# A change to a kernel

A Trainium2 kernel in Tile for eight cores. Each change is traced through the code before it is run; then its result is given, and at the end why.

## The kernel

This version passes the check below. Lines that stand in the diff are not repeated here, as marked.

~~~python
import concourse.bass as bass
from concourse import mybir
from concourse.masks import make_identity
from concourse.libnrt import (
    PhysicalAddress,
    get_dma_mask_from_physical,
    logical_to_physical_core_id,
    TRN2_NUM_CORES_PER_NODE as NODE,
)
from concourse.kernels.custom_comms.operand import DstId, remote_transfer
AF = mybir.ActivationFunctionType
ALU = mybir.AluOpType
f32 = mybir.dt.float32
bf = mybir.dt.bfloat16
POOL = mybir.EngineType.Pool
P = 128
L = 512
NS = 16
TC = 256
NCH = L // TC
NB = TC // P
GRP = 4
def input_shard_spec():
    return {
        "x": (("core_a", "core_b"), None, None),
        "ctx_1024": (("core_a", "core_b"), None, None),
        "L0_xattn_dt_proj_w": ("hbm", None),
        "L0_xattn_dt_proj_b": ("hbm",),
        "L0_xattn_A_log": ("hbm", None),
        "L0_xattn_D": ("hbm",),
    }
def _engines(src, dst, want, taken=0):
    free = get_dma_mask_from_physical(src, dst) & ~taken
    es = [e for e in range(16) if free >> e & 1][:want]
    assert len(es) == want
    return sum(1 << e for e in es)
def kernel(tc, ins, outs):
    nc = tc.nc
    out = outs[0]
    x, ctx = ins["x"], ins["ctx_1024"]
    V, S, G, T = nc.vector, nc.scalar, nc.gpsimd, nc.tensor
    groups = [list(range(8))]
    pid = nc.sync.partition_id()
    par = pid % 2
    own = par * 256
    oth = 256 - own
    pidall = pid
    from contextlib import ExitStack
    with ExitStack() as es:
# ... lines 50 to 65 stand in the diff
        make_identity(nc, ident[:])
        xs = []
        for a in range(4):
            xs_ = cst.tile([P, 4 + L], bf, name=f"xs{a}")
            G.memset(xs_[:, 0:4], 0.0)
            xs.append(xs_)
        mhalf = cst.tile([P, 1], f32, name="mhalf")
        G.memset(mhalf[:], -0.5)
        W = ins["L0_xattn_in_proj_w"]
        CW = ins["L0_xattn_conv_w"]
        CB = ins["L0_xattn_conv_b"]
        XP = ins["L0_xattn_x_proj_w"]
        junk = cst.tile([P, 2], f32, name="junk")
        S.activation(out=junk[:], in_=wz[:, 0:2], func=AF.Exp)
        pids = nc.scalar.partition_id()
        pars = pids % 2
        owns = pars * 256
        oths = 256 - owns
        cws, cbs = [], []
        for i, o in enumerate((owns, oths)):
            cw = cst.tile([P, 2, 4], bf, name=f"cw{i}")
            nc.scalar.dma_start(out=cw[:], in_=CW[bass.ds(o, 256), :].rearrange("(a p) k -> p a k", p=P))
            cws.append(cw)
        ctxT = cst.tile([P, 2, L], bf, name="ctxT")
        nc.sync.dma_start_transpose(out=ctxT[:], in_=ctx[0])
        WTs = []
        for i, o in enumerate((own, oth)):
            w_ = cst.tile([P, 2, 256], bf, name=f"WT{i}")
            nc.sync.dma_start_transpose(out=w_[:], in_=W[bass.ds(o, 256), :])
            WTs.append(w_)
        gts = cst.tile([P, 2], bf, name="gts")
        dtw = cst.tile([P, 2, 16], bf, name="dtw")
        nc.gpsimd.dma_start(out=dtw[:], in_=ins["L0_xattn_dt_proj_w"][:].rearrange("(a p) r -> p a r", p=P))
        alog = cst.tile([P, 2, NS], bf, name="alog")
        nc.gpsimd.dma_start(out=alog[:], in_=ins["L0_xattn_A_log"][:].rearrange("(a p) n -> p a n", p=P))
        dtb = cst.tile([P, 2], bf, name="dtb")
        nc.gpsimd.dma_start(out=dtb[:], in_=ins["L0_xattn_dt_proj_b"][:].rearrange("(a p) -> p a", p=P))
        dsk = cst.tile([P, 2], bf, name="dsk")
        nc.gpsimd.dma_start(out=dsk[:], in_=ins["L0_xattn_D"][:].rearrange("(a p) -> p a", p=P))
        for i, o in enumerate((own, oth)):
            cb = cst.tile([P, 2], bf, name=f"cb{i}")
            nc.sync.dma_start(out=cb[:], in_=CB[bass.ds(o, 256)].rearrange("(a p) -> p a", p=P))
            cbs.append(cb)
        xp = cst.tile([48, 2, 256], bf, name="xp")
        for i, o in enumerate((own, oth)):
            nc.sync.dma_start(out=xp[:, i, :], in_=XP[:, bass.ds(o, 256)])
        xz = cst.tile([P, 2, 512], bf, name="xz")
        nc.sync.dma_start(out=gts[:, 0:1], in_=ins["g_xattn"][:].unsqueeze(0).to_broadcast([P, 1]))
# ... lines 114 to 120 stand in the diff
        warmup(10)
        aexp = cst.tile([P, 2, NS], f32, name="aexp")
        S.activation(out=aexp[:], in_=alog[:], func=AF.Exp)
        nA = cst.tile([P, 2, NS], f32, name="nA")
        S.activation(out=junk[:], in_=wz[:, 0:2], func=AF.Silu)
        nc.scalar.dma_start(out=xz[:], in_=x[0, bass.ds(owns, 256), :].rearrange("(a p) l -> p a l", p=P))
        cdg = []
        for a in range(4):
            cd_ = cst.tile([P, 4, P], bf, name=f"cdg{a}")
            eng = V if a < 2 else G
            eng.tensor_tensor(
                out=cd_[:],
                in0=ident[:].unsqueeze(1).to_broadcast([P, 4, P]),
                in1=cws[a // 2][:, a % 2, :].unsqueeze(2).to_broadcast([P, 4, P]),
                op=ALU.mult,
            )
            cdg.append(cd_)
        cbf = cst.tile([P, 4], f32, name="cbf")
        for i in range(2):
            G.tensor_copy(out=cbf[:, 2 * i : 2 * i + 2], in_=cbs[i][:])
        dtbf = cst.tile([P, 2], f32, name="dtbf")
        G.tensor_copy(out=dtbf[:], in_=dtb[:])
        G.tensor_scalar(out=nA[:], in0=aexp[:], scalar1=-1.0, scalar2=None, op0=ALU.mult)
        ddiag = cst.tile([P, 2, P], bf, name="ddiag")
        G.tensor_tensor(
            out=ddiag[:],
            in0=ident[:].unsqueeze(1).to_broadcast([P, 2, P]),
# ... lines 148 to 153 stand in the diff
            pw = ftile([16, 256], bf)
            for a in range(2):
                T.transpose(pw[:, a * P : (a + 1) * P], dtw[:, a, :], ident[:])
            V.tensor_copy(out=dtwT[:], in_=pw[:])
            px = ftile([P, 4, 48], bf)
            for a in range(4):
                T.transpose(px[:, a, :], xp[:, a // 2, (a % 2) * P : (a % 2 + 1) * P], ident[0:48, 0:48])
            V.tensor_copy(out=xpT[:], in_=px[:])
# ... lines 162 to 168 stand in the diff
        def ln_stats(src, tagn):
            st = wk.tile([P, 6], f32, name="st", tag=tagn + "s")
            V.bn_stats(out=st[:], in_=src)
            mv = wk.tile([P, 2], f32, name="mv", tag=tagn + "m")
            V.bn_aggr(out=mv[:], in_=st[:])
            ve = wk.tile([P, 1], f32, name="ve", tag=tagn + "e")
            V.tensor_scalar(out=ve[:], in0=mv[:, 1:2], scalar1=1e-5, scalar2=None, op0=ALU.add)
            rs = wk.tile([P, 1], f32, name="rs", tag=tagn + "r")
            G.tensor_tensor(out=rs[:], in0=ve[:], in1=mhalf[:], op=ALU.pow)
            nb = wk.tile([P, 1], f32, name="nb", tag=tagn + "n")
            V.scalar_tensor_tensor(out=nb[:], in0=mv[:, 0:1], scalar=-1.0, in1=rs[:], op0=ALU.mult, op1=ALU.mult)
            return rs, nb, mv
        u = [cst.tile([P, L], bf, name=f"u{a}") for a in range(4)]
        def in_proj(a):
            pp = ftile([P, L])
            for k in range(2):
# ... lines 185 to 199 stand in the diff
            for a in range(2):
                st = wk.tile([P, 6], f32, name="zs")
                V.bn_stats(out=st[:], in_=xz[:, a, :])
                zst[a] = [st]
            for a in range(2):
                mv = wk.tile([P, 2], f32, name="zm")
                V.bn_aggr(out=mv[:], in_=zst[a][0][:])
                zst[a].append(mv)
            for a in range(2):
                ve = wk.tile([P, 1], f32, name="ze")
                V.tensor_scalar(out=ve[:], in0=zst[a][1][:, 1:2], scalar1=1e-5, scalar2=None, op0=ALU.add)
                rs = wk.tile([P, 1], f32, name="zr")
                G.tensor_tensor(out=rs[:], in0=ve[:], in1=mhalf[:], op=ALU.pow)
                zst[a].append(rs)
        def zstat_b():
            for a in range(2):
                nb = wk.tile([P, 1], f32, name="zn")
                V.scalar_tensor_tensor(out=nb[:], in0=zst[a][1][:, 0:1], scalar=-1.0, in1=zst[a][2][:], op0=ALU.mult, op1=ALU.mult)
                zst[a] = (zst[a][2], nb, None)
        def zsilu(a):
            rs, nb, _ = zst[a]
            S.activation(out=sz[:, a, :], in_=xz[:, a, :], func=AF.Silu, scale=rs[:, 0:1], bias=nb[:, 0:1])
        in_proj(0)
        in_proj(1)
        conv(0)
        in_proj(2)
        wtrans()
        zstat_a()
        conv(1)
        in_proj(3)
        wprod(0)
        wprod(1)
        zstat_b()
        zsilu(0)
        conv(2)
        proj(0)
        zsilu(1)
        conv(3)
        proj(1)
        proj(2)
        proj(3)
        S.activation(out=tg[:], in_=gts[:], func=AF.Tanh)
        for k in range(4):
            T.matmul(pC[:], xpT[:, k, 32:48], u[k][:], start=(k == 0), stop=(k == 3))
        delta = [cst.tile([P, L], f32, name=f"delta{a}") for a in range(2)]
# ... lines 245 to 251 stand in the diff
        nc.sync.dma_start(out=cd[:], in_=cs[:])
        Cb = [[cst.tile([P, GRP, TC], bf, name=f"Cb{c}{g}") for g in range(NS // GRP)] for c in range(NCH)]
        def cload(c, g):
            nc.sync.dma_start(
                out=Cb[c][g][:],
                in_=cd[g * GRP : (g + 1) * GRP, c * TC : (c + 1) * TC].unsqueeze(0).to_broadcast([P, GRP, TC]),
            )
        for g in range(NS // GRP):
            cload(0, g)
        bt = cst.tile([P, L // P, NS, 2], bf, name="bt")
        pB = ftile([P, L // P, NS])
        for tb in range(L // P):
            for k in range(4):
# ... lines 265 to 272 stand in the diff
                op=ALU.mult,
# ... lines 274 to 279 stand in the diff
            for tb in range(L // P):
                T.transpose(pq[:, tb, :], du[a][:, tb * P : (tb + 1) * P], ident[:])
            (V.tensor_copy if a == 0 else S.copy)(out=duT[a][:], in_=pq[:])
        mk_du(0)
        nc.sync.dma_start_transpose(out=wdT[:, :, 0:1024], in_=ins["L0_ffn_wd"][:].rearrange("e b d -> (e b) d"))
        nc.sync.dma_start_transpose(out=wdT[:, :, 1024:1152], in_=ins["L0_ffn_ws_d"][:])
        nc.sync.dma_start_transpose(out=wuT[:, :, 0:4096], in_=ins["L0_ffn_wu"][:].rearrange("e d b -> (e d) b"))
        nc.sync.dma_start_transpose(out=wuT[:, :, 4096:4608], in_=ins["L0_ffn_ws_u"][:])
        for g in range(NS // GRP):
            cload(1, g)
        xr = cst.tile([P, NCH, 512], bf, name="xr")
        nc.sync.dma_start(
            out=xr[:],
# ... lines 293 to 332 stand in the diff
                    tb = c * NB + j
                    T.matmul(
                        py[:, j, a * P : (a + 1) * P],
                        u[a][:, tb * P : (tb + 1) * P],
                        ddiag[:, a, :],
                        start=(a == 0 and j == 0),
# ... lines 339 to 390 stand in the diff
                out=hcs[c, a, g][:, i0 : i0 + n, :],
                in0=hs[c, a, g][:, i0 : i0 + n, :],
                in1=Cb[c][g][:, i0 : i0 + n, :],
                op=ALU.mult,
            )
        def reduce(k, i0=0, n=GRP):
            c, a, g = units[k]
            fin = a == 1 and g == NS // GRP - 1
            for i in range(i0, i0 + n):
                for j in range(NB):
                    T.matmul(
                        pys[c][:, j, a * P : (a + 1) * P],
                        hcs[c, a, g][:, i, j * P : (j + 1) * P],
                        ident[:],
                        start=False,
                        stop=(fin and i == GRP - 1 and j == NB - 1),
                    )
        def gate_y(c):
            yg = wk.tile([P, NB, 256], bf, name="yg")
            V.tensor_tensor(out=yg[:], in0=pys[c][:], in1=szT[:, c * NB : (c + 1) * NB, :], op=ALU.mult)
            return yg
        def exchange(c, yg):
            rx, sem = rxs[c], cc.sems[c]
            if True:
                for arm in tc.SwitchCoreId([POOL], n=4 * NODE):
                    me = arm.logical % 8
                    first = arm.logical - me
                    base = me - me % 2
                    tr, taken = [], 0
                    for j in range(2):
                        ph = logical_to_physical_core_id(first + base + j, arm.node_id_4, trn_type="TRN2")
                        pa = PhysicalAddress.from_phys(ph)
                        m = _engines(arm.pa.phys, ph, 8, taken)
                        taken |= m
                        tr.append(
                            remote_transfer(
                                dst_ids=[DstId(rid=pa.rid, pnc=pa.pnc)],
                                dma_engine_mask=m,
                                remote_sem=sem.sem,
                                src=yg[:, j, :],
                                dst=rx[:, (me % 2) * 256 : (me % 2 + 1) * 256],
                            )
                        )
                    cc.remote_dma_fused(tr)
# ... lines 435 to 450 stand in the diff
                st = wk.tile([P, 6], f32, name="fs")
                V.bn_stats(out=st[:], in_=f.x2[:])
                f.mv = wk.tile([P, 2], f32, name="fm")
                V.bn_aggr(out=f.mv[:], in_=st[:])
                ve = wk.tile([P, 1], f32, name="fe")
# ... lines 456 to 470 stand in the diff
                f.xn = wk.tile([P, 512], bf, name="xn")
                w = 256 if f.tail else 512
                S.activation(out=f.xn[:, 0:w], in_=f.x2[:, 0:w], func=AF.Identity, scale=f.rs[:, 0:1], bias=nb[:, 0:1])
                if f.tail:
                    V.tensor_scalar(out=f.xn[:, 256:512], in0=f.x2[:, 256:512], scalar1=f.rs[:, 0:1], scalar2=nb[:, 0:1], op0=ALU.mult, op1=ALU.add)
            def normT(f):
                pT = ftile([P, 4, P], bf)
                for k in range(4):
                    T.transpose(pT[:, k, :], f.xn[:, k * P : (k + 1) * P], ident[:])
                f.xnT = [wk.tile([P, 2, P], bf, name=f"xnT{q}") for q in range(2)]
                for q in range(2):
                    if f.tail and q == 1:
# ... lines 483 to 499 stand in the diff
                V.tensor_scalar(out=f.tnh[:], in0=f.tnh[:], scalar1=1.0, scalar2=0.5, op0=ALU.add, op1=ALU.mult)
# ... lines 501 to 508 stand in the diff
                if not f.tail:
                    f.bias(g)
                for i, e in enumerate(range(g * 4, min(g * 4 + 4, 9))):
                    for k in range(4):
                        T.matmul(
                            f.ph[g][:, i, :],
                            wdT[:, k, e * P : (e + 1) * P],
                            f.xnT[k // 2][:, k % 2, :],
                            start=False,
                            stop=(k == 3 and e in (3, 7, 8)),
                        )
# ... lines 520 to 528 stand in the diff
                    T.matmul(pbc[:, i, :], sel[:, g * 4 + i, :], f.cT[:], start=True, stop=True)
                if f.tail:
                    f.pbc[g] = pbc
                else:
                    f.pbc[g] = wk.tile([P, 4, P], bf, name=f"cbT{g}")
                    S.copy(out=f.pbc[g][:], in_=pbc[:])
            def scale(f, g):
# ... lines 536 to 553 stand in the diff
            R, sem = Rs[i], cc.sems[NCH + i]
            for arm in tc.SwitchCoreId([POOL], n=4 * NODE):
                me = arm.logical % 8
                first = arm.logical - me
                ph = logical_to_physical_core_id(first, arm.node_id_4, trn_type="TRN2")
                pa = PhysicalAddress.from_phys(ph)
                cc.remote_dma_fused(
                    [
                        remote_transfer(
                            dst_ids=[DstId(rid=pa.rid, pnc=pa.pnc)],
                            dma_engine_mask=_engines(arm.pa.phys, ph, 8),
                            remote_sem=sem.sem,
                            src=fo[:],
                            dst=R[:, me, :],
                        )
                    ]
                )
        def collect(i):
            c, q, w = pieces[i]
            R, sem = Rs[i], cc.sems[NCH + i]
            for arm in tc.SwitchCoreId([POOL], n=4 * NODE):
                if arm.logical % 8 == 0:
                    cc.wait_inc(sem, 64, acquire=[R[:]])
            with tc.If(pid == 0):
                ov = out.rearrange("b (c h t) d -> c h t b d", c=NCH, h=2)
                rv = R[:].rearrange("p (b h) d -> h p b d", h=2)
                for hh in range(2):
                    nc.sync.dma_start(out=ov[c, hh, :, :, q * w : (q + 1) * w], in_=rv[hh])
        pieces = [(0, 0, 512), (1, 0, 256), (1, 1, 256)]
# ... lines 583 to 682 stand in the diff
        f1.spread(1)
        f1.gelu(1)
        f1.scale(0)
        f1.down(2)
        f1.gelu(2)
        f1.scale(1)
        collect(0)
        f1.up_start(2)
        f1.up(0, (0, 1, 2, 3))
        f1.up(1, (0, 1, 2, 3))
        f1.up(0, (8, 4, 5, 6, 7), True)
        f1.result(0)
        gather(1, f1.fo[0])
        f1.up(1, (8, 4, 5, 6, 7), True)
        f1.result(1)
        gather(2, f1.fo[1])
        collect(1)
        collect(2)
~~~

## The check

Each version is built for the chip and then run in the instruction-level simulator with its race detector on. The run must end, and the outputs must be finite and agree with the reference within bounds. A version can fail by a data race, a semaphore race, a deadlock, NaN or inf, wrong values, a read of memory that it has not written, or a refusal by the build. The simulator fills memory that was never written with NaN and refuses most reads of bytes that still belong to an earlier tile. Tile gives a tile its slot at its first write; tiles of one tag take their slots in the order in which the code first writes them, while other ready work may be reordered; a deadlock over slots is found when the kernel is built.

## Change 1, to the kernel above

~~~diff
--- before.py
+++ after.py
@@ -50,16 +50,17 @@
         cst = es.enter_context(tc.sbuf_pool(name="cst", bufs=1))
         wk = es.enter_context(tc.sbuf_pool(name="wk", bufs=2))
         hp = es.enter_context(tc.sbuf_pool(name="hp", bufs=11))
-        atp = es.enter_context(tc.sbuf_pool(name="atp", bufs=20))
         hcp = es.enter_context(tc.sbuf_pool(name="hcp", bufs=6))
-        psB = es.enter_context(tc.psum_pool(name="psB", bufs=3))
+        psB = es.enter_context(tc.psum_pool(name="psB", bufs=2))
         psY = es.enter_context(tc.psum_pool(name="psY", bufs=2))
-        psF = es.enter_context(tc.psum_pool(name="psF", bufs=3))
+        psF = es.enter_context(tc.psum_pool(name="psF", bufs=2))
         es.enter_context(tc.manual_schedule())
         def ftile(shape, dtype=f32):
             return psF.tile(shape, dtype, name="f", tag="f")
         def btile(shape, dtype=f32):
             return psB.tile(shape, dtype, name="pb", tag="pb")
+        def ytile(shape, dtype=f32):
+            return psY.tile(shape, dtype, name="py", tag="py")
         wz = cst.tile([P, 512], bf, name="wz")
         V.memset(wz[:], 0.0)
         ident = cst.tile([P, P], bf, name="ident")
@@ -114,7 +115,7 @@
         nc.sync.dma_start(out=gts[:, 1:2], in_=ins["g_ffn"][:].unsqueeze(0).to_broadcast([P, 1]))
         wdT = cst.tile([P, 4, 1152], bf, name="wdT")
         wuT = cst.tile([P, 1, 4608], bf, name="wuT")
-        warm = psY.tile([P, 512], f32, name="py")
+        warm = ytile([P, 512])
         def warmup(k):
             for _ in range(k):
                 T.matmul(warm[:], wz[:, 0:P], wz[:], start=True, stop=True)
@@ -148,6 +149,13 @@
             in1=dsk[:].unsqueeze(2).to_broadcast([P, 2, P]),
             op=ALU.mult,
         )
+        sel = cst.tile([9, 9, P], bf, name="sel")
+        G.tensor_copy(out=sel[:], in_=ident[0:9, 0:9].unsqueeze(2).to_broadcast([9, 9, P]))
+        onesb = cst.tile([P, P], bf, name="onesb")
+        G.memset(onesb[:], 1.0)
+        atb = [cst.tile([P, GRP, TC], f32, name=f"at{i}") for i in range(4)]
+        for at in atb:
+            G.memset(at[:, :, 0:1], 0.0)
         dtwT = cst.tile([16, 256], bf, name="dtwT")
         xpT = cst.tile([P, 4, 48], bf, name="xpT")
         def wtrans():
@@ -162,7 +170,7 @@
         tg = cst.tile([P, 2], f32, name="tg")
         WdT = cst.tile([P, 4, 256], bf, name="WdT")
         def wprod(i):
-            pv = psY.tile([P, 2, 256], f32, name="py")
+            pv = ftile([P, 2, 256])
             for a in range(2):
                 T.matmul(pv[:, a, :], xp[0:16, i, a * P : (a + 1) * P], dtwT[:], start=True, stop=True)
             (S.copy if i == 0 else V.tensor_copy)(out=WdT[:, 2 * i : 2 * i + 2, :], in_=pv[:])
@@ -185,15 +193,15 @@
                 T.matmul(pp[:], WTs[a // 2][:, k, (a % 2) * P : (a % 2 + 1) * P], ctxT[:, k, :], start=(k == 0), stop=(k == 1))
             V.tensor_copy(out=xs[a][:, 4:], in_=pp[:])
         def conv(a):
-            pc = ftile([P, L])
+            pc = ytile([P, L])
             for k in range(4):
                 T.matmul(pc[:], cdg[a][:, k, :], xs[a][:, 1 + k : 1 + k + L], start=(k == 0), stop=(k == 3))
             S.activation(out=u[a][:], in_=pc[:], func=AF.Silu, bias=cbf[:, a : a + 1])
-        pd = [btile([P, L]) for _ in range(2)]
+        pd = btile([P, 2, L])
         pC = btile([16, L])
         def proj(k):
             for a in range(2):
-                T.matmul(pd[a][:], WdT[:, k, a * P : (a + 1) * P], u[k][:], start=(k == 0), stop=(k == 3))
+                T.matmul(pd[:, a, :], WdT[:, k, a * P : (a + 1) * P], u[k][:], start=(k == 0), stop=(k == 3))
         sz = cst.tile([P, 2, 512], bf, name="sz")
         zst = {}
         def zstat_a():
@@ -245,7 +253,7 @@
         du = [cst.tile([P, L], bf, name=f"du{a}") for a in range(2)]
         duT = [cst.tile([P, L // P, P], bf, name=f"duT{a}") for a in range(2)]
         for a in range(2):
-            S.activation(out=delta[a][:], in_=pd[a][:], func=AF.Softplus, bias=dtbf[:, a : a + 1])
+            S.activation(out=delta[a][:], in_=pd[:, a, :], func=AF.Softplus, bias=dtbf[:, a : a + 1])
         cs = cst.tile([16, L], bf, name="cs")
         V.tensor_copy(out=cs[:], in_=pC[:])
         cd = nc.dram_tensor("cd", [NS, L], bf, kind="Internal")
@@ -265,8 +273,8 @@
                 T.matmul(pB[:, tb, :], u[k][:, tb * P : (tb + 1) * P], xpT[:, k, 16:32], start=(k == 0), stop=(k == 3))
         V.tensor_copy(out=bt[:], in_=pB[:].unsqueeze(3).to_broadcast([P, L // P, NS, 2]))
         dgB = [[cst.tile([P, GRP, P], bf, name=f"dgB{tb}{g}") for g in range(NS // GRP)] for tb in range(L // P)]
-        def mk_dgB(tb, g):
-            V.tensor_tensor(
+        def mk_dgB(tb, g, eng=V):
+            eng.tensor_tensor(
                 out=dgB[tb][g][:].rearrange("p n (q r) -> p n q r", r=2),
                 in0=ident[:].rearrange("p (q r) -> p q r", r=2).unsqueeze(1).to_broadcast([P, GRP, 64, 2]),
                 in1=bt[:, tb, g * GRP : (g + 1) * GRP].unsqueeze(2).to_broadcast([P, GRP, 64, 2]),
@@ -274,6 +282,9 @@
             )
         for j in range(NB):
             mk_dgB(j, 0)
+        for g in (2, 3):
+            for j in range(NB):
+                mk_dgB(j, g, G)
         def mk_du(a):
             V.tensor_tensor(out=du[a][:], in0=delta[a][:], in1=u[a][:], op=ALU.mult)
             pq = ftile([P, L // P, P], bf)
@@ -293,40 +304,46 @@
             in_=x[0].rearrange("(c h t) d -> h t c d", c=NCH, h=2)[bass.ds(par, 1)].squeeze(0),
         )
         gw = cst.tile([8, 512], bf, name="gw")
-        nc.gpsimd.dma_start(out=gw[:], in_=ins["L0_ffn_gate_w"][:])
+        nc.sync.dma_start(out=gw[:], in_=ins["L0_ffn_gate_w"][:])
         bd9 = cst.tile([9, P], bf, name="bd9")
-        nc.gpsimd.dma_start(out=bd9[0:8, :], in_=ins["L0_ffn_bd"][:])
-        nc.gpsimd.dma_start(out=bd9[8:9, :], in_=ins["L0_ffn_bs_d"][:].unsqueeze(0))
+        nc.sync.dma_start(out=bd9[0:8, :], in_=ins["L0_ffn_bd"][:])
+        nc.sync.dma_start(out=bd9[8:9, :], in_=ins["L0_ffn_bs_d"][:].unsqueeze(0))
         bu9 = cst.tile([9, 512], bf, name="bu9")
-        nc.gpsimd.dma_start(out=bu9[0:8, :], in_=ins["L0_ffn_bu"][:])
-        nc.gpsimd.dma_start(out=bu9[8:9, :], in_=ins["L0_ffn_bs_u"][:].unsqueeze(0))
-        identf = cst.tile([P, P], f32, name="identf")
-        G.tensor_copy(out=identf[:], in_=ident[:])
-        onesf = cst.tile([P, P], f32, name="onesf")
-        G.memset(onesf[:], 1.0)
-        sel = cst.tile([9, 9, P], bf, name="sel")
-        G.tensor_copy(out=sel[:], in_=ident[0:9, 0:9].unsqueeze(2).to_broadcast([9, 9, P]))
+        nc.sync.dma_start(out=bu9[0:8, :], in_=ins["L0_ffn_bu"][:])
+        nc.sync.dma_start(out=bu9[8:9, :], in_=ins["L0_ffn_bs_u"][:].unsqueeze(0))
         szT = cst.tile([P, 4, 256], bf, name="szT")
-        gwT = cst.tile([P, 4, 8], f32, name="gwT")
+        gwT = cst.tile([P, 4, 8], bf, name="gwT")
         S8 = cst.tile([P, 8], f32, name="S8")
-        def late_setup():
-            for tb in range(4):
-                pz = ftile([P, 256], bf)
-                for a in range(2):
-                    T.transpose(pz[:, a * P : (a + 1) * P], sz[:, a, tb * P : (tb + 1) * P], ident[:])
-                S.activation(out=szT[:, tb, :], in_=pz[:], func=AF.Copy, scale=tg[:, 0:1])
+        xrT = [cst.tile([P, 4, P], bf, name=f"xrT{c}") for c in range(NCH)]
+        a0 = cst.tile([P, 2, NS], f32, name="a0")
+        prod = cst.tile([P, 2, NS], bf, name="prod")
+        def mk_szT(tb):
+            pz = ftile([P, 256], bf)
+            for a in range(2):
+                T.transpose(pz[:, a * P : (a + 1) * P], sz[:, a, tb * P : (tb + 1) * P], ident[:])
+            S.activation(out=szT[:, tb, :], in_=pz[:], func=AF.Copy, scale=tg[:, 0:1])
+        def mk_a0():
+            for a in range(2):
+                V.tensor_scalar(out=a0[:, a, :], in0=nA[:, a, :], scalar1=delta[a][:, TC : TC + 1], scalar2=None, op0=ALU.mult)
+            S.activation(out=a0[:], in_=a0[:], func=AF.Exp)
+        def mk_xrT(c):
+            px_ = ftile([P, 4, P], bf)
+            for k in range(4):
+                T.transpose(px_[:, k, :], xr[:, c, k * P : (k + 1) * P], ident[:])
+            S.copy(out=xrT[c][:], in_=px_[:])
+        def mk_gate():
             pg = ftile([P, 4, 8], bf)
             for k in range(4):
                 T.transpose(pg[:, k, :], gw[:, k * P : (k + 1) * P], ident[0:8, 0:8])
             S.copy(out=gwT[:], in_=pg[:])
             ps8 = ftile([P, 8])
             for k in range(4):
-                T.matmul(ps8[:], onesf[:], gwT[:, k, :], start=(k == 0), stop=(k == 3))
+                T.matmul(ps8[:], onesb[:], gwT[:, k, :], start=(k == 0), stop=(k == 3))
             S.copy(out=S8[:], in_=ps8[:])
         hprev = [[None] * (NS // GRP) for _ in range(2)]
         pys = {}
         def ssm_start(c):
-            py = psY.tile([P, NB, 256], f32, name="py")
+            py = ytile([P, NB, 256])
             pys[c] = py
             for a in range(2):
                 for j in range(NB):
@@ -339,52 +356,66 @@
                         stop=False,
                     )
         units = [(c, a, g) for c in range(NCH) for a in range(2) for g in range(NS // GRP)]
-        NPAIR = 2 * len(units)
+        NU = len(units)
         pbs, hs, hcs = {}, {}, {}
         def bmm(k):
-            if k >= NPAIR:
+            if k >= NU:
                 return
-            c, a, g = units[k // 2]
-            n0 = 2 * (k % 2)
-            pb = btile([P, 2, TC])
-            for j in range(NB):
-                tb = c * NB + j
-                T.matmul(
-                    pb[:, :, j * P : (j + 1) * P],
-                    duT[a][:, tb, :],
-                    dgB[tb][g][:, n0 : n0 + 2, :],
-                    start=True,
-                    stop=True,
+            c, a, g = units[k]
+            pb = btile([P, GRP, TC])
+            for q in range(GRP // 2):
+                n0 = 2 * q
+                for j in reversed(range(NB)):
+                    tb = c * NB + j
+                    carry = c > 0 and j == 0
+                    T.matmul(
+                        pb[:, n0 : n0 + 2, j * P : (j + 1) * P],
+                        duT[a][:, tb, :],
+                        dgB[tb][g][:, n0 : n0 + 2, :],
+                        start=True,
+                        stop=not carry,
+                    )
+                    if carry:
+                        T.matmul(
+                            pb[:, n0 : n0 + 2, 0:1],
+                            ident[:],
+                            prod[:, a, g * GRP + n0 : g * GRP + n0 + 2].unsqueeze(2),
+                            start=False,
+                            stop=True,
+                        )
+            pbs[k] = pb
+        def exps(k):
+            if k >= NU:
+                return
+            c, a, g = units[k]
+            for i in range(GRP):
+                n = g * GRP + i
+                S.activation(
+                    out=atb[k % 4][:, i, 1:],
+                    in_=delta[a][:, c * TC + 1 : (c + 1) * TC],
+                    func=AF.Exp,
+                    scale=nA[:, a, n : n + 1],
                 )
-            pbs[k] = pb
-        ats = {}
-        def exps(k):
-            if k >= NPAIR:
-                return
-            c, a, g = units[k // 2]
-            for i in range(2):
-                n = g * GRP + 2 * (k % 2) + i
-                at = atp.tile([P, TC], f32, name="at")
-                S.activation(
-                    out=at[:], in_=delta[a][:, c * TC : (c + 1) * TC], func=AF.Exp, scale=nA[:, a, n : n + 1]
-                )
-                ats[k, i] = at
         def scans(k):
-            c, a, g = units[k // 2]
-            if k % 2 == 0:
-                hs[c, a, g] = hp.tile([P, GRP, TC], bf, name="h")
-                hcs[c, a, g] = hcp.tile([P, GRP, TC], bf, name="hc")
-            h = hs[c, a, g]
-            for i in range(2):
-                m = 2 * (k % 2) + i
-                V.tensor_tensor_scan(
-                    out=h[:, m, :],
-                    data0=ats[k, i][:],
-                    data1=pbs[k][:, i, :],
-                    initial=0.0 if c == 0 else hs[0, a, g][:, m, TC - 1 : TC],
-                    op0=ALU.mult,
-                    op1=ALU.add,
-                )
+            c, a, g = units[k]
+            h = hs[c, a, g] = hp.tile([P, GRP, TC], bf, name="h")
+            hcs[c, a, g] = hcp.tile([P, GRP, TC], bf, name="hc")
+            V.tensor_tensor_scan(
+                out=h[:].rearrange("p n t -> p (n t)"),
+                data0=atb[k % 4][:].rearrange("p n t -> p (n t)"),
+                data1=pbs[k][:].rearrange("p n t -> p (n t)"),
+                initial=0.0,
+                op0=ALU.mult,
+                op1=ALU.add,
+            )
+        def carry_out(k):
+            c, a, g = units[k]
+            G.tensor_tensor(
+                out=prod[:, a, g * GRP : (g + 1) * GRP],
+                in0=a0[:, a, g * GRP : (g + 1) * GRP],
+                in1=hs[c, a, g][:, :, TC - 1],
+                op=ALU.mult,
+            )
         def cmul(eng, k, i0, n):
             c, a, g = units[k]
             eng.tensor_tensor(
@@ -435,16 +466,22 @@
                 cc.wait_inc(sem, 16, acquire=[rx[:]])
             return rx
         class FFN:
-            def __init__(f, c, alloc, tail):
-                f.c, f.alloc, f.tail = c, alloc, tail
+            def __init__(f, c, tail):
+                f.c, f.tail = c, tail
                 f.ph = {}
                 f.ge = {}
                 f.pbc = {}
                 f.hT = [wk.tile([P, 4 if g < 2 else 1, P], bf, name=f"hT{g}") for g in range(3)]
             def bias(f, g):
                 n = 4 if g < 2 else 1
-                f.ph[g] = f.alloc([P, n, P])
-                T.matmul(f.ph[g][:], bd9[:], sel[:, g * 4 : g * 4 + n, :], start=True, stop=False)
+                if f.tail:
+                    if g == 0:
+                        f.pA = btile([P, 8, P])
+                        f.pB = btile([P, 2, 512])
+                    f.ph[g] = f.pA[:, 4 * g : 4 * g + 4, :] if g < 2 else f.pB[:, 0:1, 0:P]
+                else:
+                    f.ph[g] = ytile([P, n, P])[:]
+                T.matmul(f.ph[g], bd9[:], sel[:, g * 4 : g * 4 + n, :], start=True, stop=False)
             def x2_stat(f, rx):
                 f.x2 = wk.tile([P, 512], f32, name="x2")
                 V.tensor_tensor(out=f.x2[:], in0=xr[:, f.c, :], in1=rx[:], op=ALU.add)
@@ -456,15 +493,17 @@
                 V.tensor_scalar(out=ve[:], in0=f.mv[:, 1:2], scalar1=1e-5, scalar2=None, op0=ALU.add)
                 f.rs = wk.tile([P, 1], f32, name="fr")
                 G.tensor_tensor(out=f.rs[:], in0=ve[:], in1=mhalf[:], op=ALU.pow)
-            def logits(f):
-                pf = ftile([P, 4, P])
+            def logits(f, rx):
+                pr = ftile([P, 4, P], bf)
                 for k in range(4):
-                    T.transpose(pf[:, k, :], f.x2[:, k * P : (k + 1) * P], identf[:])
-                x2T = wk.tile([P, 4, P], f32, name="x2T")
-                S.copy(out=x2T[:], in_=pf[:])
+                    T.transpose(pr[:, k, :], rx[:, k * P : (k + 1) * P], ident[:])
+                rxT = wk.tile([P, 4, P], bf, name="rxT")
+                S.copy(out=rxT[:], in_=pr[:])
                 f.plg = ftile([P, 8])
                 for k in range(4):
-                    T.matmul(f.plg[:], x2T[:, k, :], gwT[:, k, :], start=(k == 0), stop=(k == 3))
+                    T.matmul(f.plg[:], xrT[f.c][:, k, :], gwT[:, k, :], start=(k == 0), stop=False)
+                for k in range(4):
+                    T.matmul(f.plg[:], rxT[:, k, :], gwT[:, k, :], start=False, stop=(k == 3))
             def norm(f):
                 nb = wk.tile([P, 1], f32, name="fn")
                 V.scalar_tensor_tensor(out=nb[:], in0=f.mv[:, 0:1], scalar=-1.0, in1=f.rs[:], op0=ALU.mult, op1=ALU.mult)
@@ -483,17 +522,18 @@
                         V.tensor_copy(out=f.xnT[q][:], in_=pT[:, 2 * q : 2 * q + 2, :])
                     else:
                         S.copy(out=f.xnT[q][:], in_=pT[:, 2 * q : 2 * q + 2, :])
-            def gate1(f):
+            def gate1a(f):
                 nm = wk.tile([P, 1], f32, name="nm")
                 V.tensor_scalar(out=nm[:], in0=f.mv[:, 0:1], scalar1=-1.0, scalar2=None, op0=ALU.mult)
                 f.lg = wk.tile([P, 8], f32, name="lg")
                 V.scalar_tensor_tensor(out=f.lg[:], in0=S8[:], scalar=nm[:, 0:1], in1=f.plg[:], op0=ALU.mult, op1=ALU.add)
                 f.m8 = wk.tile([P, 8], f32, name="m8")
                 V.max(out=f.m8[:], in_=f.lg[:])
-                hb = wk.tile([P, 1], f32, name="hb")
-                V.tensor_scalar(out=hb[:], in0=f.m8[:, 0:1], scalar1=f.m8[:, 1:2], scalar2=-0.5, op0=ALU.add, op1=ALU.mult)
+                f.hb = wk.tile([P, 1], f32, name="hb")
+                V.tensor_scalar(out=f.hb[:], in0=f.m8[:, 0:1], scalar1=f.m8[:, 1:2], scalar2=-0.5, op0=ALU.add, op1=ALU.mult)
+            def gate1b(f):
                 lc = wk.tile([P, 8], f32, name="lc")
-                V.tensor_scalar(out=lc[:], in0=f.lg[:], scalar1=hb[:, 0:1], scalar2=f.rs[:, 0:1], op0=ALU.add, op1=ALU.mult)
+                V.tensor_scalar(out=lc[:], in0=f.lg[:], scalar1=f.hb[:, 0:1], scalar2=f.rs[:, 0:1], op0=ALU.add, op1=ALU.mult)
                 f.tnh = wk.tile([P, 8], f32, name="tnh")
                 S.activation(out=f.tnh[:], in_=lc[:], func=AF.Tanh)
             def gate2(f):
@@ -501,8 +541,10 @@
                 cmb = wk.tile([P, 9], bf, name="cmb")
                 V.memset(cmb[:, 8:9], 1.0)
                 V.scalar_tensor_tensor(out=cmb[:, 0:8], in0=f.lg[:], scalar=f.m8[:, 1:2], in1=f.tnh[:], op0=ALU.is_ge, op1=ALU.mult)
+                f.cmb = cmb
+            def gate3(f):
                 pcT = ftile([9, P], bf)
-                T.transpose(pcT[:], cmb[:], ident[:])
+                T.transpose(pcT[:], f.cmb[:], ident[:])
                 f.cT = wk.tile([9, P], bf, name="cT")
                 (V.tensor_copy if f.tail else S.copy)(out=f.cT[:], in_=pcT[:])
             def down(f, g):
@@ -520,9 +562,9 @@
             def gelu(f, g):
                 if g < 2:
                     f.ge[g] = wk.tile([P, 4, P], bf, name=f"ge{g}")
-                    S.activation(out=f.ge[g][:], in_=f.ph[g][:], func=AF.Gelu)
+                    S.activation(out=f.ge[g][:], in_=f.ph[g], func=AF.Gelu)
                 else:
-                    S.activation(out=f.hT[2][:], in_=f.ph[2][:], func=AF.Gelu)
+                    S.activation(out=f.hT[2][:], in_=f.ph[2], func=AF.Gelu)
             def spread(f, g):
                 pbc = ftile([P, 4, P])
                 for i in range(4):
@@ -536,18 +578,18 @@
                 V.tensor_tensor(out=f.hT[g][:], in0=f.ge[g][:], in1=f.pbc[g][:], op=ALU.mult)
             def up_start(f, nh):
                 f.nh, f.w = nh, 512 // nh
-                f.po = [(f.alloc if f.tail else ftile)([P, f.w]) for _ in range(nh)]
+                f.po = [f.pB[:, 1, 0:256], ytile([P, 256])[:]] if f.tail else [ftile([P, 512])[:]]
                 for q in range(nh):
-                    T.matmul(f.po[q][:], f.cT[:], bu9[:, q * f.w : (q + 1) * f.w], start=True, stop=False)
+                    T.matmul(f.po[q], f.cT[:], bu9[:, q * f.w : (q + 1) * f.w], start=True, stop=False)
             def up(f, q, es_, last=False):
                 for e in es_:
                     o = e * 512 + q * f.w
-                    T.matmul(f.po[q][:], f.hT[e // 4][:, e % 4, :], wuT[:, 0, o : o + f.w], start=False, stop=(last and e == es_[-1]))
+                    T.matmul(f.po[q], f.hT[e // 4][:, e % 4, :], wuT[:, 0, o : o + f.w], start=False, stop=(last and e == es_[-1]))
             def result(f, q):
                 if q == 0:
                     f.fo = [wk.tile([P, f.w], bf, name=f"fo{f.c}{i}") for i in range(f.nh)]
                 V.scalar_tensor_tensor(
-                    out=f.fo[q][:], in0=f.po[q][:], scalar=tg[:, 1:2], in1=f.x2[:, q * f.w : (q + 1) * f.w], op0=ALU.mult, op1=ALU.add
+                    out=f.fo[q][:], in0=f.po[q], scalar=tg[:, 1:2], in1=f.x2[:, q * f.w : (q + 1) * f.w], op0=ALU.mult, op1=ALU.add
                 )
         def gather(i, fo):
             c, q, w = pieces[i]
@@ -583,100 +625,103 @@
         rxs = [cst.tile([P, 512], bf, name=f"rx{c}") for c in range(NCH)]
         Rs = [cst.tile([P, 8, w], bf, name=f"R{i}") for i, (c, q, w) in enumerate(pieces)]
         NG = NS // GRP
-        HALF = NPAIR // 2
-        EA = 6
-        LAG = 4
+        HALF = NU // 2
+        EA = 2
         for k in range(EA):
             exps(k)
         ssm_start(0)
+        bmm(0)
         for j in range(NB):
             mk_dgB(j, 1)
-        bmm(0)
-        bmm(1)
-        res0 = []
-        f0 = None
-        for k in range(NPAIR):
-            exps(k + EA)
-            bmm(k + 2)
-            scans(k)
-            u_ = k // 2
-            if k == 1:
-                mk_du(1)
-            if k == 8:
-                late_setup()
-            if k == 13:
-                cc = es.enter_context(
-                    tc.collective(replica_groups=groups, shared_outs=[t[:] for t in rxs + Rs], sems=NCH + len(pieces))
-                )
-            if k in (1, 3):
-                for j in range(NB):
-                    mk_dgB(j, u_ + 2)
-            elif k in (9, 11, 13, 15):
-                for j in range(NB):
-                    mk_dgB(NB + j, u_ - 4)
-            if k % 2 == 1 and k < NPAIR - 1:
-                cmul(G, u_, 0, GRP)
-            r = k - LAG
-            if r >= 0 and r % 2 == 1:
-                reduce(r // 2)
+        f0 = FFN(0, False)
+        f1 = FFN(1, True)
+        for k in range(NU):
+            c, a, g = units[k]
             if k == HALF:
                 ssm_start(1)
-                f0 = FFN(0, ftile, False)
-            if k == HALF + 4:
+            exps(k + EA)
+            bmm(k + 1)
+            scans(k)
+            if k == 0:
+                mk_du(1)
+                mk_a0()
+            if k < NU - 1:
+                cmul(G, k, 0, GRP)
+            if c == 0:
+                carry_out(k)
+            if k >= 2:
+                reduce(k - 2)
+            if 0 <= k + 2 - HALF < NG:
+                for j in range(NB):
+                    mk_dgB(NB + j, k + 2 - HALF)
+            if 2 <= k < 6:
+                mk_szT(k - 2)
+            if k == 6:
+                cc = es.enter_context(
+                    tc.collective(
+                        replica_groups=groups, shared_outs=[t[:] for t in rxs + Rs], sems=NCH + len(pieces)
+                    )
+                )
+            if k == 7:
+                mk_gate()
+                mk_xrT(0)
+            if k == 8:
+                mk_xrT(1)
+            if k == HALF + 1:
                 yg = gate_y(0)
                 rx = exchange(0, yg)
-            if k == HALF + 6:
+            if k == HALF + 2:
                 f0.x2_stat(rx)
-                f0.logits()
-            if k == HALF + 8:
+                f0.logits(rx)
+            if k == HALF + 3:
                 f0.norm()
-                f0.gate1()
+                f0.gate1a()
+                f0.gate1b()
                 f0.normT()
-            if k == HALF + 9:
+            if k == HALF + 4:
                 f0.gate2()
+                f0.gate3()
                 f0.down(0)
-            if k == HALF + 10:
+            if k == HALF + 5:
                 f0.gelu(0)
                 f0.spread(0)
                 f0.down(1)
-            if k == HALF + 11:
+                f0.spread(1)
+                f0.gelu(1)
+                f0.down(2)
+            if k == HALF + 6:
                 f0.scale(0)
-                f0.gelu(1)
-                f0.spread(1)
-                f0.down(2)
-            if k == HALF + 12:
                 f0.scale(1)
                 f0.gelu(2)
-            if k == HALF + 13:
                 f0.up_start(1)
                 f0.up(0, (8, 0, 1, 2, 3, 4, 5, 6, 7), True)
-            if k == HALF + 14:
-                f0.result(0)
-        for r in range(NPAIR - LAG, NPAIR):
-            if r % 2 == 1 and r < NPAIR - 1:
-                reduce(r // 2)
-        for i in range(GRP):
-            cmul(V, len(units) - 1, i, 1)
-            reduce(len(units) - 1, i, 1)
-        yg = gate_y(1)
-        f1 = FFN(1, btile, True)
-        for g in range(3):
-            f1.bias(g)
-        warm2 = psY.tile([P, 512], f32, name="py")
+        warm2 = None
         def keep_warm(k):
             for _ in range(k):
                 T.matmul(warm2[:], wz[:, 0:P], wz[:], start=True, stop=True)
-        keep_warm(6)
+        warm2 = ytile([P, 512])
+        reduce(NU - 2)
+        keep_warm(5)
+        for i in range(GRP):
+            cmul(V, NU - 1, i, 1)
+            reduce(NU - 1, i, 1)
+        yg = gate_y(1)
+        f0.result(0)
+        for g in range(3):
+            f1.bias(g)
+        keep_warm(5)
         rx = exchange(1, yg)
         gather(0, f0.fo[0])
+        f1.logits(rx)
         f1.x2_stat(rx)
-        f1.logits()
-        keep_warm(3)
+        keep_warm(7)
+        f1.gate1a()
         f1.norm()
-        f1.gate1()
+        f1.gate1b()
         f1.normT()
+        f1.gate2()
         f1.down(0)
-        f1.gate2()
+        f1.gate3()
         f1.gelu(0)
         f1.down(1)
         f1.spread(0)
~~~

### Trace

1. Hunks in order.
- Pools: `atp` goes; `psB` and `psF` drop from 3 to 2 bufs; `ytile` gives psY the single tag "py".
- `warm` and `conv` take ytile; `wprod` takes ftile.
- `sel`, `onesb` and four `atb` tiles (column 0 zeroed by G) are set up early.
- `pd` becomes one [P,2,512] btile.
- `mk_dgB` gains an engine argument; groups 2 and 3 for j=0,1 run on G.
- `gw`, `bd9`, `bu9` loads move to sync; `gwT` becomes bf.
- `late_setup` splits into `mk_szT`, `mk_gate`; `mk_xrT`, `mk_a0`, `prod` are new.
- `bmm`, `exps`, `scans` work on whole units; the carry enters by a matmul; `carry_out` is new.
- FFN: logits from `xrT` and `rxT`; f1 lives in `pA`, `pB`; gate1 and gate2 split.
- Driver: 16 trips with a new placement, and `warm2` earlier.

2. PSUM space. The largest pb tile is `[P, GRP, TC]` f32: 4*256*4 = 4096 bytes, two banks. 2*2 (psB) + 2*1 (psY) + 2*1 (psF) = 8 banks, exactly what exists. `pA` [P,8,128] and `pB` [P,2,512] are also 4096 bytes. The largest ftile, [P,2,256] or [P,512] f32, is 2048 bytes. It fits.

3. Does one matmul cross a bank? `pb[:, n0 : n0 + 2, j * P : (j + 1) * P]`: n0=0 lies in bytes 0-2047, n0=2 in 2048-4095, N=256. `pd[:, a, :]` is one bank each. None crosses.

4. Written bits in `bmm`. The Trainium skill's PSUM page says a start clears the bits, not the data, of the whole bank. Order in one bank for c=1: j=1 start, j=0 start, then the carry with start=False. The j=0 start clears j=1's bits but leaves its data; j=0 then sets its own columns, 0 among them. The carry addresses `pb[:, n0:n0+2, 0:1]`, bits set, so it adds. In the other order, j=1's start would fall after the carry and hurt nothing either. Shapes: ident [128,128], rhs `prod[...].unsqueeze(2)` [128,2,1], out [128,2,1].

5. Is the flattened scan the same recurrence? It runs over 1024 elements with initial 0. `G.memset(at[:, :, 0:1], 0.0)` makes elements 0, 256, 512, 768 of data0 zero, so each state restarts as h = pb. `exps` writes `[:, i, 1:]`, 255 columns, from delta columns c*256+1..c*256+255: the zero survives every reuse and all 1024 values are written. For c=1 the first element needs b + exp(nA*delta[256])*h[255]. `a0` uses `delta[a][:, TC : TC + 1]` times nA, then Exp; `carry_out` multiplies by `hs[c,a,g][:, :, TC-1]`. It matches, with one extra bf16 rounding on the carry.

6. Is `prod` written before its read? `mk_a0` at k=0 precedes `carry_out(0)`. bmm(8), issued at k=7 ahead of carry_out(7), reads a=0 g=0, written at k=0. bmm(15), issued at k=14, reads a=1 g=3, written at k=7. Each slice is written once.

7. dgB supply. bmm(0) uses g=0, made early; bmm(1) at k=0 uses g=1, made before the loop; g=2,3 come from G. For c=1 `k + 2 - HALF` makes g=0 at k=6, 1 at 7, 2 at 8, 3 at 9; bmm(8), (9), (10), (11) are issued at 7, 8, 9, 10. Each is one trip ahead. duT[1] is made at k=0, read by bmm(4) at k=3. The G call has SBUF operands only.

8. Slots of pb. Writes: pd, pC, unit 0, 1, ... Unit 0 takes pd's slot after the Softplus reads; unit 1 takes pC's after `cs`. bmm(k+1) waits for scans(k-1), issued a trip earlier. pA and pB follow the scans of 14 and 15. No cycle.

9. Slots of py: warm, conv 0..3, py0, py1 (k=8). reduce(7) runs at k=9 before gate_y(0), freeing py0. f0's ph0 (k=12) takes that slot; could ph1 or ph2 stall behind py1, live to the end? At k=13 `gelu(0)` precedes `down(1)`, and `gelu(1)` precedes `down(2)`, so one slot cycles. S also holds the copies of spread(0) and spread(1) before gelu(1), but those need only earlier PE work. warm2 follows gelu(2) at k=14; f1's po[1] takes py1's after gate_y(1). Closed.

10. Slots of f. f0's plg (k=10) is read by gate1a at k=11; pT takes pr's slot, pcT plg's. f0.po, written at k=14, is freed by `f0.result(0)`, which precedes f1.logits needing two. f1's pbc0 and pbc1 hold both until scale(0), scale(1), with no ftile written between. This order does not jam.

11. f1's shared tiles. ph[0], ph[1] are separate banks of pA; ph[2] is pB's first bank, po[0] = `pB[:, 1, 0:256]` its second. up_start's start therefore cannot clear ph[2]. Gelu reading pA's first bank beside down(1) in the second is a different bank.

12. Logits: (xr + rx)·gw split into two sums in one group of eight matmuls, start once, stop once. rx, xr and gw are bf, their transposes go to bf PSUM tiles, so no operand loses precision. xrT[0] is made at k=7, xrT[1] at 8. PE's read of rx follows `acquire=[rx[:]]`.

13. f1 order: logits, x2_stat, gate1a (mv, plg), norm, gate1b (hb, rs), gate2 (cmb), gate3 (cT): each name is set before use. szT is filled at k=2..5, read at k=9; S8 at k=7, read at k=11.

14. Loads on sync: a cast there is refused, since casting DMA is SWDGE only per the skill's DMA page. The dtype of the gate weights and biases is not printed. Neighbouring inputs, `ins["L0_ffn_wd"]` among them, go into bf tiles through sync transposes that require 2-byte data, so bf16 inputs are the consistent reading; this stays a small residue.

15. reduce coverage: loop 0..13, then 14, then 15 in four parts with `fin` stop. SBUF: 20 KiB of `atp` leaves, 16 KiB of `atb` arrives; xrT and rxT (4 KiB) are met by identf, onesf and x2T leaving (5 KiB).

16. Weighing: no fault was found. The riskiest new access is the carry accumulation into column 0; it closes with `start=False` directly after j=0's start in the same bank, and with the zero column of `atb`. The forecast is a pass, with dtype on the moved loads as the main doubt.

Verdict before the run: it passes the check (chance of passing: 85 in 100).

### Result

The version passed the check.

## Why change 1 passed

A near version read memory that it had not written, or went out of bounds:

~~~text
concourse.bass_interp.WorkerFailure: Worker process crashed during simulation: 1 (exit code 1), 2 (exit code 1), 3 (exit code 1), 4 (exit code 1), 5 (exit code 1), 6 (exit code 1), 7 (exit code 1), 8 (exit code 1)
Worker 1 raised RuntimeError: Attempt to read data for sbuf tensor a0_413 (id: 105) accessed memory that's uninitialized
(The other workers' errors are in this exception's `raised`, and on stderr.)
~~~

From that version to this one:

~~~diff
--- before.py
+++ after.py
@@ -645,4 +645,5 @@
             if k == 0:
                 mk_du(1)
+                mk_a0()
             if k < NU - 1:
                 cmul(G, k, 0, GRP)
@@ -656,6 +657,4 @@
             if 2 <= k < 6:
                 mk_szT(k - 2)
-            if k == 1:
-                mk_a0()
             if k == 6:
                 cc = es.enter_context(
~~~

The easiest break is the setup of `a0`, which `carry_out` multiplies into the carry. `carry_out(k)` runs on every trip with `c == 0`, so its first read of `a0` is at k=0. `a0` is a fresh tile whose only writers are in `mk_a0`: the V `tensor_scalar`, then the in-place Exp.

This version calls `mk_a0()` under `if k == 0:`, above `if c == 0: carry_out(k)`. Tile therefore sees a write followed by a read and orders them across engines.

The near version called it under `if k == 1:`, below that block. The reads of trips 0 and 1 then came first in program order, so no write preceded them. All eight workers crashed, and worker 1's message names `a0_413` as uninitialized. It does not name the instruction; it is likely the G `tensor_tensor` of `carry_out(0)`.

The rule comes from the code and the check: a read traced before any write has no producer to wait for, and here the simulator refused it. The later links hold too. `prod` is written slice by slice in trips 0 to 7, and `bmm(8)`, issued at k=7, reads only the slice written at k=0. The carry matmul uses `start=False` onto column 0 just after j=0's start set its bits.

On a chip. No chip run of this version is shown, and a pass in the simulator leaves that open.

The trace in hindsight. The forecast was right. Step 6 decided it: "`mk_a0` at k=0 precedes `carry_out(0)`", which is the very order the near version broke. The last step named the carry accumulation as the riskiest access instead; that access is closed by steps 4 and 5. Step 14 rested on a guess about unprinted input dtypes; the pass settles that the build accepted the moved sync loads. The pass also shows that this build met no slot deadlock, which is what steps 8 to 10 concluded.

To carry over. When a per-trip correction reads a precomputed tile inside an unrolled loop, find the first trip that reads it and check that the call filling the tile stands earlier in that same trip or before it.
